# A change to a kernel

A Trainium2 kernel in raw Bass. Each change is traced through the code before it is run; then its result is given, and at the end why.

## The inputs

From the reference program:

~~~python
kernel_name = 'mk_prb_d1_jaxref_r4_e408e8'
_drawn_inputs = setup_inputs
def setup_inputs(seed: int=0):
    np.random.seed(seed)
    _w = jnp.asarray
    def _L0_attn_setup():
        import jax, jax.numpy as jnp
        import numpy as np
        EPS = 0.0001
        key = jax.random.key(seed)
        ks = jax.random.split(key, 8)
        B, S, D, N = (4, 1024, 256, 64)
        return {'tokens': jax.random.normal(ks[0], (B, S, D), dtype=jnp.float32), 'norm_w': jnp.ones((D,), dtype=jnp.float32), 'W_in': jax.random.normal(ks[1], (N, D), dtype=jnp.float32) * (1.0 / np.sqrt(D)), 'b_in': jax.random.normal(ks[2], (N,), dtype=jnp.float32) * 0.02, 'W_out': jax.random.normal(ks[3], (D, N), dtype=jnp.float32) * (1.0 / np.sqrt(N)), 'b_out': jax.random.normal(ks[4], (D,), dtype=jnp.float32) * 0.02, 'W_skip': jax.random.normal(ks[5], (D, D), dtype=jnp.float32) * (1.0 / np.sqrt(D)), 'b_skip': jax.random.normal(ks[6], (D,), dtype=jnp.float32) * 0.02, 'log_decay': jnp.zeros((N,), dtype=jnp.float32)}
    _L0_attn_in = _L0_attn_setup()
    def _L0_ffn_setup():
        import jax, jax.numpy as jnp
        import numpy as np
        B, S, H, I, E = (2, 1024, 256, 128, 8)
        key = jax.random.key(seed)
        ks = jax.random.split(key, 5)
        scale_h = 1.0 / np.sqrt(H)
        scale_i = 1.0 / np.sqrt(I)
        return {'hidden_states': jax.random.normal(ks[0], (B, S, H), dtype=jnp.float32), 'gate_w': jax.random.normal(ks[1], (E, H), dtype=jnp.float32) * scale_h, 'w_gate': jax.random.normal(ks[2], (E, I, H), dtype=jnp.float32) * scale_h, 'w_up': jax.random.normal(ks[3], (E, I, H), dtype=jnp.float32) * scale_h, 'w_down': jax.random.normal(ks[4], (E, H, I), dtype=jnp.float32) * scale_i}
    _L0_ffn_in = _L0_ffn_setup()
    _d = {'L0_attn_tokens': _L0_attn_in['tokens'], 'L0_attn_norm_w': _L0_attn_in['norm_w'], 'L0_attn_W_in': _L0_attn_in['W_in'], 'L0_attn_b_in': _L0_attn_in['b_in'], 'L0_attn_W_out': _L0_attn_in['W_out'], 'L0_attn_b_out': _L0_attn_in['b_out'], 'L0_attn_W_skip': _L0_attn_in['W_skip'], 'L0_attn_b_skip': _L0_attn_in['b_skip'], 'L0_attn_log_decay': _L0_attn_in['log_decay'], 'L0_ffn_gate_w': _L0_ffn_in['gate_w'], 'L0_ffn_w_gate': _L0_ffn_in['w_gate'], 'L0_ffn_w_up': _L0_ffn_in['w_up'], 'L0_ffn_w_down': _L0_ffn_in['w_down']}
    _x0 = _d['L0_attn_tokens']
    _d['L0_attn_tokens'] = jax.random.normal(jax.random.fold_in(jax.random.key(seed), 1), (2, 2048, 256), dtype=_x0.dtype)
    del _x0
    return _d
def setup_inputs(seed=0):
    import zlib
    import numpy as np
    out = dict(_drawn_inputs(seed))
    spreads = {'L0_attn_norm_w': (1.0, 0.2), 'L0_attn_log_decay': (0.0, 0.485)}
    factors = {'L0_attn_b_in': 3.839, 'L0_attn_b_out': 7.522, 'L0_attn_b_skip': 7.031}
    for name, (base, spread) in spreads.items():
        noise = np.random.default_rng([zlib.crc32(name.encode()), seed]).standard_normal(out[name].shape)
        drawn = base * np.exp(spread * noise) if base else spread * noise
        out[name] = jnp.asarray(drawn.astype(out[name].dtype))
    for name, factor in factors.items():
        out[name] = (out[name] * factor).astype(out[name].dtype)
    return out
~~~

## The kernel

This version passes the check below.

~~~python
from contextlib import ExitStack
import concourse.bass as bass
import numpy as np
from concourse import mybir
F32 = mybir.dt.float32
F32R = mybir.dt.float32r
BF16 = mybir.dt.bfloat16
I32 = mybir.dt.int32
ALU = mybir.AluOpType
ACT = mybir.ActivationFunctionType
AX = mybir.AxisListType.X
P = 128
LN_EPS = 1e-5
RMS_EPS = 1e-4
def program(nc, tokens, w_tok_t, norm_w, w_out_t, b_in, b_out, b_skip, log_decay, w_gate_up_t, w_down_t, out):
    TOKENS, D = tokens.shape
    BATCHES = 2
    SEQ = TOKENS // BATCHES
    N = w_out_t.shape[0]
    E = w_down_t.shape[1]
    INNER = w_down_t.shape[0]
    DC = D // P
    PROJ = w_tok_t.shape[1]
    STEPS = SEQ // P
    GROUPS = STEPS // 2
    GROUP_TILES = 2 * BATCHES
    REGION = TOKENS + P
    PAD_BLOCK = E * REGION
    ROW = 2 * D + 16
    ID_COL = 2 * D
    WEIGHT_COL = ID_COL + 1
    SETS = 3
    FULL_SLOTS = TOKENS // P
    SLOTS = FULL_SLOTS + E
    RING = 8
    NO_TOKEN = 1 << 20
    PADS = SLOTS
    assert BATCHES * N == P and INNER == P and DC == 2 and PROJ == D + E + N and FULL_SLOTS % RING == 0 and E % RING == 0
    with ExitStack() as ctx:
        def sb(name, shape, dt=F32):
            return ctx.enter_context(nc.sbuf_tensor(name, shape, dt))
        def sem(name):
            return ctx.enter_context(nc.semaphore(name))
        def sems(name, n):
            return [sem(f"{name}{i}") for i in range(n)]
        table = nc.dram_tensor("expert_rows", [PAD_BLOCK + P, ROW], F32).ap()
        ident = sb("ident", [P, P])
        before = sb("before", [P, P], BF16)
        ones = sb("ones", [P, P], BF16)
        rev = sb("rev", [P, E])
        ebase = sb("ebase", [P, E])
        ones_e = sb("ones_e", [P, E])
        restart = sb("restart", [P, E, GROUP_TILES + 1], BF16)
        slot_no = sb("slot_no", [P, FULL_SLOTS])
        slot_row = sb("slot_row", [P, FULL_SLOTS])
        token_ids = sb("token_ids", [P, GROUPS * GROUP_TILES], I32)
        minus_half = sb("minus_half", [P, 2 * GROUP_TILES])
        pad_rows = sb("pad_rows", [P, ROW])
        w_tok = sb("w_tok", [P, DC, PROJ])
        nw = sb("nw", [P, DC])
        w_out = [sb(f"w_out{b}", [P, D]) for b in range(BATCHES)]
        bias_in = sb("bias_in", [P, PROJ])
        bias = sb("bias", [P, PROJ], F32R)
        ones_r = sb("ones_r", [P, P], F32R)
        decay = sb("decay", [P, 1])
        w_gu = sb("w_gu", [P, E * DC * 2 * INNER])
        w_dn = sb("w_dn", [P, E * D])
        nothing = sb("nothing", [P, 1])
        func_set = sb("func_set", [P, 1])
        x_all = sb("x_all", [P, GROUPS * GROUP_TILES, D])
        stats = [sb(f"stats{h}", [P, GROUP_TILES, 6]) for h in range(SETS)]
        mean_var = [sb(f"mean_var{h}", [P, GROUP_TILES, 2]) for h in range(SETS)]
        pow_in = [sb(f"pow_in{h}", [P, 2, GROUP_TILES]) for h in range(SETS)]
        pow_out = [sb(f"pow_out{h}", [P, 2, GROUP_TILES]) for h in range(SETS)]
        res_scale = [sb(f"res_scale{h}", [P, GROUP_TILES]) for h in range(SETS)]
        res_bias = [sb(f"res_bias{h}", [P, GROUP_TILES]) for h in range(SETS)]
        half_inv_rms = [sb(f"half_inv_rms{h}", [P, GROUP_TILES]) for h in range(SETS)]
        xT = [sb(f"xT{k}", [P, DC, BATCHES, P]) for k in range(2)]
        logits = [sb(f"logits{h}", [P, GROUP_TILES, E]) for h in range(SETS)]
        inputs = [sb(f"inputs{h}", [P, GROUP_TILES, N]) for h in range(SETS)]
        state = [sb(f"state{k}", [P, P]) for k in range(2)]
        res = [sb(f"res{h}", [P, GROUP_TILES, D]) for h in range(SETS)]
        row = [sb(f"row{h}", [P, GROUP_TILES, ROW]) for h in range(SETS)]
        top = sb("top", [P, GROUP_TILES])
        top_true = sb("top_true", [P, GROUP_TILES])
        tanh_top = sb("tanh_top", [P, GROUP_TILES])
        is_top = sb("is_top", [P, GROUP_TILES, E])
        cand = sb("cand", [P, GROUP_TILES, E])
        first = sb("first", [P, GROUP_TILES])
        chosen = sb("chosen", [P, E, GROUP_TILES + 1], BF16)
        counted = sb("counted", [P, E, GROUP_TILES + 1], BF16)
        at_all = sb("at_all", [P, E, GROUP_TILES])
        at_own = sb("at_own", [P, E, GROUP_TILES])
        place_f = sb("place_f", [P, GROUP_TILES])
        place = [sb(f"place{h}", [P, GROUP_TILES], I32) for h in range(SETS)]
        count = sb("count", [P, E])
        count_i = sb("count_i", [P, E], I32)
        full_i = sb("full_i", [P, E], I32)
        full = sb("full", [P, E])
        full_end = sb("full_end", [P, E])
        done_e = sb("done_e", [P, FULL_SLOTS, E])
        done_f = sb("done_f", [P, FULL_SLOTS, E])
        slot_e = sb("slot_e", [P, FULL_SLOTS])
        slot_f = sb("slot_f", [P, FULL_SLOTS])
        slot_a = sb("slot_a", [P, FULL_SLOTS])
        slot_b = sb("slot_b", [P, FULL_SLOTS])
        first_row = sb("first_row", [P, SLOTS + E], I32)
        expert_of = sb("expert_of", [P, SLOTS], I32)
        block_in = [sb(f"block_in{u}", [P, ROW]) for u in range(RING)]
        bT = [sb(f"bT{u}", [P, DC * P]) for u in range(2)]
        silu = [sb(f"silu{u}", [P, INNER]) for u in range(2)]
        act = [sb(f"act{u}", [P, INNER]) for u in range(2)]
        aT = [sb(f"aT{u}", [P, P]) for u in range(2)]
        result = [sb(f"result{u}", [P, D]) for u in range(RING)]
        banks = ctx.enter_context(nc.psum_tensor("banks", [P, 8, 512], F32))
        bank = [banks[:, i, :] for i in range(8)]
        ps_xT = bank[0:2]
        ps_y = bank[2:6]
        ps_uT = bank[6]
        ps_rank = bank[7]
        ps_bT, ps_gu, ps_aT, ps_dn = bank[0:2], bank[2:4], bank[4:6], bank[6:8]
        s_x = sems("x_loaded", SETS)
        s_wtok, s_wout, s_bias, s_nw, s_decay, s_wgu, s_wdn = (
            sem(f"{n}_loaded") for n in ("w_tok", "w_out", "bias", "norm_w", "decay", "w_gate_up", "w_down"))
        s_set = sem("pool_setup")
        s_const = sem("constants_ready")
        s_wready = sem("weights_ready")
        s_bias0 = sem("bias_rows_zeroed")
        s_aset = sem("decay_tanh_and_bias_rounded")
        s_stats = sem("stats_ready")
        s_pow = sem("powers_ready")
        s_coef = sem("coefficients_ready")
        s_xr = sem("normalised_ready")
        s_psxT = sem("transposed_in_psum")
        s_xT = sem("transposed_ready")
        s_y = sem("projected")
        s_lu = sem("logits_and_inputs_ready")
        s_uT = sem("inputs_transposed")
        s_scan = sem("states_ready")
        s_wo = sem("states_projected")
        s_base = sem("base_ready")
        s_res = sem("residual_ready")
        s_top = sem("top_ready")
        s_tanh = sem("tanh_ready")
        s_ch = sem("chosen_ready")
        s_rank = sem("ranks_ready")
        s_go = sem("pool_goes_on")
        s_place = sem("places_ready")
        s_sent = sems("rows_sent", SETS)
        s_free = sem("rows_free")
        s_v = sem("vector_order")
        s_cnt = sem("counts_in_psum")
        s_tab = sem("slot_tables_ready")
        s_padblk = sem("pad_block_written")
        s_pad = sem("padding_written")
        s_in = sems("block_loaded", RING)
        s_psbT = sem("block_transposed_in_psum")
        s_bT = sem("block_transposed")
        s_gu = sem("gate_up_ready")
        s_silu = sem("silu_ready")
        s_act = sem("act_ready")
        s_psaT = sem("act_transposed_in_psum")
        s_aT = sem("act_transposed")
        s_dn = sem("down_ready")
        s_r = sem("result_ready")
        s_out = sems("result_sent", RING)
        block = ctx.enter_context(nc.Block())
        SPARE_Y = 2 * BATCHES
        SPARE_XT = 2
        SPARE_SCAN = 1
        SPARE_BASE = 2 * BATCHES
        SPARE_FREE = SETS
        SPARE_RING = 2
        LOOPED = (GROUPS - 2) // SETS
        STEP_COUNT = 11
        assert GROUPS == SETS * LOOPED + 2
        def over_groups(eng, body):
            with eng.Fori(0, LOOPED) as it:
                for h in range(SETS):
                    body(it * SETS + h, it, h, 2)
            for h in range(2):
                body(SETS * LOOPED + h, LOOPED, h, 1 - h)
        def over_blocks(eng, stages, turn=None):
            most = max(lead for lead, _ in stages)
            if turn:
                turn(0, 2)
            for j in range(-most, 0):
                for lead, step in stages:
                    if j + lead >= 0:
                        step(0, j + lead)
            with eng.Fori(0, SLOTS // RING - 1) as i:
                if turn:
                    turn(i, RING + 2)
                for u in range(RING):
                    for lead, step in stages:
                        step(i, u + lead)
            if turn:
                turn(SLOTS // RING - 1, RING)
            for u in range(RING):
                for lead, step in stages:
                    if u + lead < RING:
                        step(SLOTS // RING - 1, u + lead)
        @block.sync
        def _(sp):
            def load_x(g, it, h):
                if not (isinstance(it, int) and it == 0):
                    sp.wait_ge(s_x[h], 32 * it)
                for b in range(BATCHES):
                    src = tokens[bass.ds(g * 2 * P + b * SEQ, 2 * P), :].rearrange("(k p) d -> p k d", p=P)
                    dst = x_all[:, bass.ds(g * GROUP_TILES, GROUP_TILES), :].rearrange(
                        "p (k b) d -> p b k d", b=BATCHES)[:, b]
                    sp.dma_start(dst, src).then_inc(s_x[h], 16)
            sp.sem_inc(s_free, SPARE_FREE)
            load_x(0, 0, 0)
            sp.dma_start(w_tok[:, :, :], w_tok_t.rearrange("(c p) n -> p c n", p=P)).then_inc(s_wtok, 16)
            sp.dma_start(nw[:, :], norm_w).then_inc(s_nw, 16)
            load_x(1, 0, 1)
            for b in range(BATCHES):
                sp.dma_start(w_out[b][b * N:(b + 1) * N, :], w_out_t).then_inc(s_wout, 16)
            load_x(2, 0, 2)
            for g in range(SETS, GROUPS):
                load_x(g, g // SETS, g % SETS)
            sp.dma_start(w_gu[:, :], w_gate_up_t.rearrange("p e n -> p (e n)")).then_inc(s_wgu, 16)
            sp.dma_start(w_dn[:, :], w_down_t.rearrange("p e n -> p (e n)")).then_inc(s_wdn, 16)
            sp.wait_ge(s_const, 2)
            sp.dma_start(table[PAD_BLOCK:PAD_BLOCK + P, :], pad_rows[:, :]).then_inc(s_padblk, 16)
            def rows_sent(g, it, h, left):
                if left == 2:
                    sp.wait_ge(s_sent[h], (it + 1) * 16 * GROUP_TILES)
                    sp.sem_inc(s_free, 1)
            over_groups(sp, rows_sent)
            def first_rows(i):
                regs = [sp.alloc_register(f"first_row{i if isinstance(i, int) else ''}_{u}") for u in range(RING)]
                sp.load(regs, first_row[0:1, bass.ds(i * RING, RING)])
                return [bass.RuntimeValue.of_register_unchecked(r, min_val=0, max_val=PAD_BLOCK) for r in regs]
            sp.wait_ge(s_tab, 1)
            for h in range(SETS):
                sp.wait_ge(s_sent[h], 16 * GROUP_TILES * len(range(h, GROUPS, SETS)))
            sp.wait_ge(s_padblk, 16)
            def load_blocks(i, reused):
                for u, r in enumerate(first_rows(i)):
                    if reused:
                        sp.wait_ge(s_out[u], i * 16)
                    sp.dma_start(block_in[u][:, :], table[bass.ds(r, P), :]).then_inc(s_in[u], 16)
            load_blocks(0, False)
            for r in first_rows(SLOTS // RING):
                sp.dma_start(table[bass.ds(r, P), :], pad_rows[:, :]).then_inc(s_pad, 16)
            with sp.Fori(1, FULL_SLOTS // RING) as i:
                load_blocks(i, True)
            sp.wait_ge(s_pad, 16 * E)
            with sp.Fori(FULL_SLOTS // RING, SLOTS // RING) as i:
                load_blocks(i, True)
            for u in range(RING):
                sp.wait_ge(s_out[u], 16 * (SLOTS // RING))
        @block.gpsimd
        def _(pool):
            pool.memset(minus_half[:, :], -0.5).then_inc(s_set, 1)
            pool.memset(ident[:, :], 0.0).then_inc(s_set, 1)
            pool.memset(before[:, :], 1.0).then_inc(s_set, 1)
            pool.wait_ge(s_set, 3)
            pool.affine_select(out=ident[:, :], in_=ident[:, :], compare_op=ALU.not_equal, fill=1.0, base=0,
                               pattern=[[-1, P]], channel_multiplier=1).then_inc(s_set, 1)
            pool.affine_select(out=before[:, :], in_=before[:, :], compare_op=ALU.is_gt, fill=0.0, base=0,
                               pattern=[[1, P]], channel_multiplier=-1).then_inc(s_set, 1)
            pool.memset(ones[:, :], 1.0)
            pool.memset(ones_e[:, :], 1.0)
            pool.wait_ge(s_set, 5)
            pool.memset(state[1][:, P - 1:P], 0.0)
            pool.memset(restart[:, :, 1:], 1.0)
            pool.memset(restart[:, :, 0:1], 0.0)
            pool.memset(counted[:, :, GROUP_TILES:], 0.0)
            iota = dict(allow_small_or_imprecise_dtypes=True)
            pool.iota(rev[:, :], pattern=[[-1, E]], base=E, channel_multiplier=0, **iota)
            pool.iota(ebase[:, :], pattern=[[REGION, E]], base=0, channel_multiplier=0, **iota)
            pool.iota(token_ids[:, :], pattern=[[2 * P, GROUPS], [P, 2], [SEQ, BATCHES]], base=0,
                      channel_multiplier=1)
            for h in range(SETS):
                pool.memset(row[h][:, :, WEIGHT_COL + 1:ROW], 0.0)
            pool.iota(slot_no[:, :], pattern=[[1, FULL_SLOTS]], base=0, channel_multiplier=0, **iota)
            pool.iota(slot_row[:, :], pattern=[[P, FULL_SLOTS]], base=0, channel_multiplier=0, **iota)
            pool.iota(expert_of[:, FULL_SLOTS:SLOTS], pattern=[[1, E]], base=0, channel_multiplier=0).then_inc(s_const, 1)
            pool.memset(pad_rows[:, 0:ID_COL], 0.0)
            pool.memset(pad_rows[:, ID_COL + 1:ROW], 0.0)
            pool.memset(pad_rows[:, ID_COL:ID_COL + 1].bitcast(I32), NO_TOKEN).then_inc(s_const, 1)
            def powers(g, h):
                pool.wait_ge(s_stats, g + 1)
                pool.tensor_tensor(pow_out[h][:, :, :], pow_in[h][:, :, :],
                                   minus_half[:, :].rearrange("p (a t) -> p a t", a=2), ALU.pow).then_inc(s_pow, 1)
            powers(0, 0)
            powers(1, 1)
            def group(g, it, h, left):
                if left == 2:
                    powers(g + 2, (h + 2) % SETS)
                pool.wait_ge(s_place, g + 1)
                for t in range(GROUP_TILES):
                    pool.wait_ge(s_base, g * GROUP_TILES + t + 1 + SPARE_BASE)
                    pool.sem_inc(s_go, 1)
                    pool.indirect_dma_start(table, bass.IndirectOffsetOnAxis(place[h][:, t:t + 1], 0),
                                            row[h][:, t, :], None).then_inc(s_sent[h], 16)
            over_groups(pool, group)
            def send(i, u):
                pool.wait_ge(s_r, i * RING + u + 1 + SPARE_RING)
                pool.sem_inc(s_go, 1)
                pool.indirect_dma_start(
                    out, bass.IndirectOffsetOnAxis(block_in[u][:, ID_COL:ID_COL + 1].bitcast(I32), 0),
                    result[u][:, :], None, bounds_check=TOKENS - 1, oob_is_err=False).then_inc(s_out[u], 16)
            with pool.Fori(0, SLOTS // RING) as i:
                for u in range(RING):
                    send(i, u)
        @block.scalar
        def _(a):
            a.dma_start(decay[0:N, :], log_decay.rearrange("(n o) -> n o", o=1)).then_inc(s_decay, 16)
            a.dma_start(decay[N:2 * N, :], log_decay.rearrange("(n o) -> n o", o=1)).then_inc(s_decay, 16)
            one_row = lambda v: v.rearrange("(o n) -> o n", o=1)
            a.wait_ge(s_bias0, 1)
            for r in (0, P // 2):
                a.dma_start(bias_in[r:r + 1, 0:D], one_row(b_out)).then_inc(s_bias, 16)
                a.dma_start(bias_in[r + 1:r + 2, 0:D], one_row(b_skip)).then_inc(s_bias, 16)
                a.dma_start(bias_in[r:r + 1, D + E:PROJ], one_row(b_in)).then_inc(s_bias, 16)
            a.wait_ge(s_const, 1)
            a.activation(func_set[:, :], minus_half[:, 0:1], ACT.Silu)
            a.wait_ge(s_decay, 32)
            a.activation(decay[:, :], decay[:, :], ACT.Tanh, scale=0.5).then_inc(s_aset, 1)
            a.wait_ge(s_bias, 16 * 6)
            a.activation(bias[:, :], bias_in[:, :], ACT.Copy).then_inc(s_aset, 1)
            a.sem_inc(s_xT, SPARE_XT)
            a.sem_inc(s_bT, SPARE_RING)
            a.sem_inc(s_aT, SPARE_RING)
            def copy_xT(s, k):
                a.wait_ge(s_psxT, s + 1)
                a.wait_ge(s_y, (s - 1) * BATCHES + SPARE_Y)
                a.activation(xT[k][:, :, :, :].rearrange("p c b n -> p (c b n)"), ps_xT[k][:, :],
                             ACT.Copy).then_inc(s_xT, 1)
            def copy_lu(s, h, k):
                a.wait_ge(s_y, (s + 1) * BATCHES + SPARE_Y)
                tiles = slice(BATCHES * k, BATCHES * (k + 1))
                y = banks[:, 2 + 2 * k:4 + 2 * k, :]
                a.activation(logits[h][:, tiles, :], y[:, :, D:D + E], ACT.Copy)
                a.activation(inputs[h][:, tiles, :], y[:, :, D + E:PROJ], ACT.Copy).then_inc(s_lu, 1)
            def residual(g, h, k):
                if k == 0:
                    a.wait_ge(s_coef, g + 1)
                for t in range(k * BATCHES, (k + 1) * BATCHES):
                    ins = a.activation(res[h][:, t, :], x_all[:, bass.ds(g * GROUP_TILES + t, 1), :].rearrange(
                        "p o d -> p (o d)"), ACT.Identity, bias=res_bias[h][:, t:t + 1],
                        scale=res_scale[h][:, t:t + 1])
                ins.then_inc(s_res, 1)
            copy_xT(0, 0)
            copy_xT(1, 1)
            copy_lu(0, 0, 0)
            def group(g, it, h, left):
                residual(g, h, 0)
                copy_lu(g * 2 + 1, h, 1)
                if left:
                    copy_xT(g * 2 + 2, 0)
                residual(g, h, 1)
                a.wait_ge(s_top, g + 1)
                a.activation(tanh_top[:, :], top_true[:, :], ACT.Tanh).then_inc(s_tanh, 1)
                if left:
                    copy_lu(g * 2 + 2, (h + 1) % SETS, 0)
                    copy_xT(g * 2 + 3, 1)
            over_groups(a, group)
            def copy_bT(i, u):
                a.wait_ge(s_psbT, i * RING + u + 1)
                a.wait_ge(s_gu, i * RING + u - 1 + SPARE_RING)
                a.activation(bT[u % 2][:, :], ps_bT[u % 2][:, 0:DC * P], ACT.Copy).then_inc(s_bT, 1)
            def gate(i, u):
                a.wait_ge(s_gu, i * RING + u + 1 + SPARE_RING)
                a.wait_ge(s_act, i * RING + u - 1 + SPARE_RING)
                a.activation(silu[u % 2][:, :], ps_gu[u % 2][:, 0:INNER], ACT.Silu,
                             scale=block_in[u % RING][:, WEIGHT_COL:WEIGHT_COL + 1]).then_inc(s_silu, 1)
            def copy_aT(i, u):
                a.wait_ge(s_psaT, i * RING + u + 1)
                a.wait_ge(s_dn, i * RING + u - 1 + SPARE_RING)
                a.activation(aT[u % 2][:, :], ps_aT[u % 2][:, 0:P], ACT.Copy).then_inc(s_aT, 1)
            over_blocks(a, [(3, copy_bT), (2, gate), (1, copy_aT)])
        @block.tensor
        def _(pe):
            pe.sem_inc(s_y, SPARE_Y)
            pe.sem_inc(s_gu, SPARE_RING)
            pe.sem_inc(s_dn, SPARE_RING)
            def transpose_x(s, h, k):
                pe.wait_ge(s_xr, s + 1)
                pe.wait_ge(s_xT, s - 1 + SPARE_XT)
                for c in range(DC):
                    for b in range(BATCHES):
                        ins = pe.transpose(ps_xT[k][:, (c * BATCHES + b) * P:(c * BATCHES + b + 1) * P],
                                           row[h][:, 2 * k + b, c * P:(c + 1) * P], ident[:, :])
                ins.then_inc(s_psxT, 1)
            def project(s, k):
                pe.wait_ge(s_xT, s + 1 + SPARE_XT)
                for b in range(BATCHES):
                    pe.wait_ge(s_base, (s - 2) * BATCHES + b + 1 + SPARE_BASE)
                    y = ps_y[2 * k + b][:, 0:PROJ]
                    pe.matmul(y, ones_r[:, :], bias[:, :], start=True, stop=False)
                    for c in range(DC):
                        ins = pe.matmul(y, xT[k][:, c, b, :], w_tok[:, c, :], start=False, stop=(c == DC - 1))
                    ins.then_inc(s_y, 1)
            def transpose_u(s, h, k):
                pe.wait_ge(s_lu, s + 1)
                pe.wait_ge(s_scan, s + SPARE_SCAN)
                pe.transpose(ps_uT[:, 0:P], inputs[h][:, 2 * k:2 * k + 2, :].rearrange("p b n -> p (b n)"), ident[:, :]).then_inc(s_uT, 1)
            def project_states(s, k):
                pe.wait_ge(s_scan, s + 1 + SPARE_SCAN)
                for b in range(BATCHES):
                    pe.matmul(ps_y[2 * k + b][:, 0:D], state[k][:, :], w_out[b][:, :], start=False, stop=True,
                              skip_group_check=True).then_inc(s_wo, 1)
            pe.wait_ge(s_const, 1)
            transpose_x(0, 0, 0)
            transpose_x(1, 0, 1)
            pe.wait_ge(s_wready, 1)
            pe.wait_ge(s_wout, 16 * BATCHES)
            project(0, 0)
            def group(g, it, h, left):
                transpose_u(g * 2, h, 0)
                project(g * 2 + 1, 1)
                if left:
                    transpose_x(g * 2 + 2, (h + 1) % SETS, 0)
                project_states(g * 2, 0)
                transpose_u(g * 2 + 1, h, 1)
                if left:
                    project(g * 2 + 2, 0)
                pe.wait_ge(s_ch, g + 1)
                ranks = ps_rank[:, 0:E * GROUP_TILES].rearrange("p (e t) -> p e t", e=E)
                pe.matmul(ranks, before[:, :], chosen[:, :, 1:], start=True, stop=False)
                pe.matmul(ranks, ones[:, :], counted[:, :, 0:GROUP_TILES], start=False, stop=True).then_inc(s_rank, 1)
                if left:
                    transpose_x(g * 2 + 3, (h + 1) % SETS, 1)
                project_states(g * 2 + 1, 1)
            over_groups(pe, group)
            pe.wait_ge(s_place, GROUPS)
            pe.matmul(ps_rank[:, 0:E], ones[:, :], counted[:, :, GROUP_TILES], start=True, stop=True).then_inc(s_cnt, 1)
            pe.wait_ge(s_tab, 1)
            pe.wait_ge(s_wgu, 16)
            pe.wait_ge(s_wdn, 16)
            experts = []
            def load_experts(i, n):
                regs = [pe.alloc_register(f"experts{n}_{u}") for u in range(n)]
                pe.load(regs, expert_of[0:1, bass.ds(i * RING, n)])
                experts[:] = [bass.RuntimeValue.of_register_unchecked(r, min_val=0, max_val=E - 1) for r in regs]
            def transpose_block(i, u):
                pe.wait_ge(s_in[u % RING], i * 16 + (u // RING + 1) * 16)
                pe.wait_ge(s_bT, i * RING + u - 1 + SPARE_RING)
                for c in range(DC):
                    ins = pe.transpose(ps_bT[u % 2][:, c * P:(c + 1) * P], block_in[u % RING][:, c * P:(c + 1) * P],
                                       ident[:, :])
                ins.then_inc(s_psbT, 1)
            def gate_up(i, u):
                pe.wait_ge(s_bT, i * RING + u + 1 + SPARE_RING)
                pe.wait_ge(s_act, i * RING + u - 1 + SPARE_RING)
                for c in range(DC):
                    ins = pe.matmul(ps_gu[u % 2][:, 0:2 * INNER], bT[u % 2][:, c * P:(c + 1) * P],
                                    w_gu[:, bass.ds(experts[u] * (DC * 2 * INNER) + c * 2 * INNER, 2 * INNER)],
                                    start=(c == 0), stop=(c == DC - 1))
                ins.then_inc(s_gu, 1)
            def transpose_act(i, u):
                pe.wait_ge(s_act, i * RING + u + 1 + SPARE_RING)
                pe.wait_ge(s_aT, i * RING + u - 1 + SPARE_RING)
                pe.transpose(ps_aT[u % 2][:, 0:P], act[u % 2][:, :], ident[:, :]).then_inc(s_psaT, 1)
            def down(i, u):
                pe.wait_ge(s_aT, i * RING + u + 1 + SPARE_RING)
                pe.wait_ge(s_r, i * RING + u - 1 + SPARE_RING)
                pe.matmul(ps_dn[u % 2][:, 0:D], aT[u % 2][:, :], w_dn[:, bass.ds(experts[u] * D, D)],
                          start=True, stop=True).then_inc(s_dn, 1)
            over_blocks(pe, [(3, transpose_block), (2, gate_up), (1, transpose_act), (0, down)], load_experts)
        @block.vector
        def _(v):
            v.sem_inc(s_scan, SPARE_SCAN)
            v.sem_inc(s_base, SPARE_BASE)
            v.sem_inc(s_act, SPARE_RING)
            v.sem_inc(s_r, SPARE_RING)
            step = Step(v, s_v)
            def x_tile(g, t):
                return x_all[:, bass.ds(g * GROUP_TILES + t, 1), :].rearrange("p o d -> p (o d)")
            def statistics(g, it, h):
                v.wait_ge(s_x[h], it * 32 + 32)
                for t in range(GROUP_TILES):
                    ins = v.bn_stats(stats[h][:, t, :], x_tile(g, t))
                return step.mark(ins)
            def mean_variance(h, tiles):
                for t in tiles:
                    ins = v.bn_aggr(mean_var[h][:, t, :], stats[h][:, t, :])
                return ins
            def power_bases(h):
                v.tensor_scalar(pow_in[h][:, 0, :], mean_var[h][:, :, 1], 1.0 + RMS_EPS, LN_EPS * RMS_EPS,
                                ALU.mult, ALU.add)
                v.tensor_scalar(pow_in[h][:, 1, :], mean_var[h][:, :, 1], LN_EPS, None, ALU.add).then_inc(s_stats, 1)
            def all_statistics(g, it, h):
                step.wait(statistics(g, it, h))
                v.memset(nothing[:, :], 0.0)
                step(mean_variance(h, range(GROUP_TILES)))
                power_bases(h)
            def normalise(g, h, k):
                if k == 0:
                    v.wait_ge(s_pow, g + 1)
                    v.wait_ge(s_free, g + 1 - SETS + SPARE_FREE)
                for t in range(k * BATCHES, (k + 1) * BATCHES):
                    ins = v.tensor_scalar(row[h][:, t, 0:D], x_tile(g, t), mean_var[h][:, t, 0:1],
                                          pow_out[h][:, 0, t:t + 1], ALU.subtract, ALU.mult)
                ins.then_inc(s_xr, 1)
            def coefficients(h):
                m = step.mark(v.tensor_tensor(half_inv_rms[h][:, :], pow_out[h][:, 0, :], pow_out[h][:, 1, :],
                                              ALU.mult))
                v.tensor_scalar(res_scale[h][:, :], pow_out[h][:, 1, :], 1.0, None, ALU.add)
                v.scalar_tensor_tensor(res_bias[h][:, :], mean_var[h][:, :, 0], -1.0, pow_out[h][:, 1, :],
                                       ALU.mult, ALU.mult).then_inc(s_coef, 1)
                return m
            def half_inverse_rms(h, m):
                step.wait(m)
                v.scalar_tensor_tensor(half_inv_rms[h][:, :], half_inv_rms[h][:, :], 0.5, pow_in[h][:, 0, :],
                                       ALU.mult, ALU.mult)
            def scan(s, k):
                v.wait_ge(s_uT, s + 1)
                v.tensor_tensor_scan(state[k][:, :], decay[:, 0:1].to_broadcast([P, P]), ps_uT[:, 0:P],
                                     state[1 - k][:, P - 1:P], ALU.mult, ALU.add).then_inc(s_scan, 1)
            def add_residual(g, h, k, b):
                v.wait_ge(s_res, g * 2 + k + 1)
                v.wait_ge(s_wo, (g * 2 + k) * BATCHES + b + 1)
                v.tensor_tensor(row[h][:, 2 * k + b, D:2 * D], ps_y[2 * k + b][:, 0:D], res[h][:, 2 * k + b, :],
                                ALU.add).then_inc(s_base, 1)
            def places(g, h):
                v.wait_ge(s_rank, g + 1)
                step(v.tensor_tensor(at_all[:, :, :], ps_rank[:, 0:E * GROUP_TILES].rearrange("p (e t) -> p e t", e=E),
                                     ebase[:, :].unsqueeze(2).to_broadcast([P, E, GROUP_TILES]), ALU.add))
                step(v.tensor_tensor(at_own[:, :, :], at_all[:, :, :], chosen[:, :, 1:], ALU.mult))
                step(v.tensor_reduce(place_f[:, :], at_own[:, :, :].rearrange("p e t -> p t e"), AX, ALU.add))
                v.tensor_copy(place[h][:, :], place_f[:, :]).then_inc(s_place, 1)
            v.memset(bias_in[:, :], 0.0).then_inc(s_bias0, 1)
            for b in range(BATCHES):
                v.memset(w_out[b][(1 - b) * N:(2 - b) * N, :], 0.0)
            v.memset(ones_r[:, :].bitcast(F32), 1.0)
            all_statistics(0, 0, 0)
            v.wait_ge(s_wtok, 16)
            v.wait_ge(s_nw, 16)
            for c in range(DC):
                for lo, hi in ((0, D), (D + E, PROJ)):
                    v.tensor_scalar(w_tok[:, c, lo:hi], w_tok[:, c, lo:hi], nw[:, c:c + 1], None, ALU.mult)
            v.wait_ge(s_aset, 2)
            v.tensor_scalar(decay[:, :], decay[:, :], 0.5, 0.5, ALU.mult, ALU.add)
            v.tensor_tensor(bias[P // 2:P, :], bias_in[P // 2:P, :], bias[P // 2:P, :].bitcast(F32),
                            ALU.subtract).then_inc(s_wready, 1)
            v.wait_ge(s_const, 1)
            normalise(0, 0, 0)
            normalise(0, 0, 1)
            half_inverse_rms(0, coefficients(0))
            all_statistics(1, 0, 1)
            before_groups = step.n
            def group(g, it, h, left):
                step.begin(g * STEP_COUNT + before_groups)
                next1, next2 = (h + 1) % SETS, (h + 2) % SETS
                by_tile = [P, GROUP_TILES, E]
                if left:
                    normalise(g + 1, next1, 0)
                scan(g * 2, 0)
                if left:
                    normalise(g + 1, next1, 1)
                    m_rms = coefficients(next1)
                if left == 2:
                    m_stats = statistics(g + 2, it + (h + 2) // SETS, next2)
                if left:
                    half_inverse_rms(next1, m_rms)
                v.wait_ge(s_lu, g * 2 + 2)
                m = step.mark(v.tensor_reduce(top[:, :], logits[h][:, :, :], AX, ALU.max))
                if left == 2:
                    step.wait(m_stats)
                    v.memset(nothing[:, :], 0.0)
                    mean_variance(next2, (0, 1))
                step.wait(m)
                v.tensor_tensor(top_true[:, :], top[:, :], half_inv_rms[h][:, :], ALU.mult).then_inc(s_top, 1)
                m = step.mark(v.tensor_tensor(is_top[:, :, :], logits[h][:, :, :],
                                              top[:, :].unsqueeze(2).to_broadcast(by_tile), ALU.is_ge))
                if left == 2:
                    m_mean = step.mark(mean_variance(next2, (2, 3)))
                step.wait(m)
                m = step.mark(v.tensor_tensor(cand[:, :, :], is_top[:, :, :], rev[:, :].unsqueeze(1).to_broadcast(by_tile),
                                              ALU.mult))
                v.tensor_copy(row[h][:, :, ID_COL].bitcast(I32), token_ids[:, bass.ds(g * GROUP_TILES, GROUP_TILES)])
                v.tensor_copy(chosen[:, :, 0:1], counted[:, :, GROUP_TILES:])
                step.wait(m)
                m = step.mark(v.tensor_reduce(first[:, :], cand[:, :, :], AX, ALU.max))
                if left == 2:
                    step.wait(m_mean)
                    power_bases(next2)
                step.wait(m)
                m = step.mark(v.tensor_tensor(chosen[:, :, 1:].rearrange("p e t -> p t e"),
                                              rev[:, :].unsqueeze(1).to_broadcast(by_tile),
                                              first[:, :].unsqueeze(2).to_broadcast(by_tile), ALU.is_equal))
                step.wait(m)
                v.tensor_tensor_scan(counted[:, :, :].rearrange("p e t -> p (e t)"),
                                     restart[:, :, :].rearrange("p e t -> p (e t)"),
                                     chosen[:, :, :].rearrange("p e t -> p (e t)"), 0.0,
                                     ALU.mult, ALU.add).then_inc(s_ch, 1)
                for b in range(BATCHES):
                    add_residual(g, h, 0, b)
                scan(g * 2 + 1, 1)
                v.wait_ge(s_tanh, g + 1)
                v.scalar_tensor_tensor(row[h][:, :, WEIGHT_COL], tanh_top[:, :], 1.0, half_inv_rms[h][:, :],
                                       ALU.add, ALU.mult)
                places(g, h)
                for b in range(BATCHES):
                    add_residual(g, h, 1, b)
                assert left < 2 or step.n == STEP_COUNT, step.n
                step.skip(STEP_COUNT)
            over_groups(v, group)
            step.begin(GROUPS * STEP_COUNT + before_groups)
            v.wait_ge(s_cnt, 1)
            step(v.tensor_copy(count[:, :], ps_rank[:, 0:E]))
            v.tensor_tensor(first_row[:, PADS:PADS + E], count[:, :], ebase[:, :], ALU.add)
            step(v.tensor_copy(count_i[:, :], count[:, :]))
            step(v.tensor_scalar(full_i[:, :], count_i[:, :], 7, None, ALU.arith_shift_right))
            step(v.tensor_copy(full[:, :], full_i[:, :]))
            v.scalar_tensor_tensor(first_row[:, FULL_SLOTS:SLOTS], full[:, :], float(P), ebase[:, :], ALU.mult, ALU.add)
            step(v.tensor_tensor_scan(full_end[:, :], ones_e[:, :], full[:, :], 0.0, ALU.mult, ALU.add))
            by_slot = [P, FULL_SLOTS, E]
            step(v.tensor_tensor(done_e[:, :, :], slot_no[:, :].unsqueeze(2).to_broadcast(by_slot),
                                 full_end[:, :].unsqueeze(1).to_broadcast(by_slot), ALU.is_ge))
            v.tensor_reduce(slot_e[:, :], done_e[:, :, :], AX, ALU.add)
            step(v.tensor_tensor(done_f[:, :, :], done_e[:, :, :], full[:, :].unsqueeze(1).to_broadcast(by_slot),
                                 ALU.mult))
            v.scalar_tensor_tensor(slot_a[:, :], slot_e[:, :], float(REGION), slot_row[:, :], ALU.mult, ALU.add)
            step(v.tensor_reduce(slot_f[:, :], done_f[:, :, :], AX, ALU.add))
            v.tensor_scalar(expert_of[:, 0:FULL_SLOTS], slot_e[:, :], float(E - 1), None, ALU.min)
            step(v.scalar_tensor_tensor(slot_b[:, :], slot_f[:, :], -float(P), slot_a[:, :], ALU.mult, ALU.add))
            v.tensor_scalar(first_row[:, 0:FULL_SLOTS], slot_b[:, :], float(PAD_BLOCK), None,
                            ALU.min).then_inc(s_tab, 1)
            def product(i, u):
                v.wait_ge(s_silu, i * RING + u + 1)
                v.scalar_tensor_tensor(act[u % 2][:, :], ps_gu[u % 2][:, INNER:2 * INNER],
                                       block_in[u % RING][:, WEIGHT_COL:WEIGHT_COL + 1], silu[u % 2][:, :],
                                       ALU.mult, ALU.mult).then_inc(s_act, 1)
            def add_terms(i, u):
                v.wait_ge(s_dn, i * RING + u + 1 + SPARE_RING)
                v.tensor_tensor(result[u % RING][:, :], ps_dn[u % 2][:, 0:D], block_in[u % RING][:, D:2 * D],
                                ALU.add).then_inc(s_r, 1)
            over_blocks(v, [(2, product), (0, add_terms)])
class Step:
    def __init__(self, eng, sem):
        self.eng, self.sem, self.base, self.n = eng, sem, 0, 0
    def begin(self, base):
        self.base, self.n = base, 0
    def mark(self, ins):
        ins.then_inc(self.sem, 1)
        self.n += 1
        return self.base + self.n
    def wait(self, value):
        self.eng.wait_ge(self.sem, value)
    def __call__(self, ins):
        self.wait(self.mark(ins))
    def skip(self, n):
        if self.n < n:
            self.eng.sem_inc(self.sem, n - self.n)
def kernel(L0_attn_tokens, L0_attn_norm_w, L0_attn_W_in, L0_attn_b_in, L0_attn_W_out, L0_attn_b_out,
           L0_attn_W_skip, L0_attn_b_skip, L0_attn_log_decay, L0_ffn_gate_w, L0_ffn_w_gate, L0_ffn_w_up,
           L0_ffn_w_down):
    import concourse.bacc as bacc
    from concourse.bass_utils import run_bass_kernel_spmd
    B, S, D = L0_attn_tokens.shape
    E, I, _ = L0_ffn_w_gate.shape
    w_tok = np.concatenate([np.asarray(w).T for w in (L0_attn_W_skip, L0_ffn_gate_w, L0_attn_W_in)], axis=1)
    w_gu = np.stack([np.asarray(L0_ffn_w_gate), np.asarray(L0_ffn_w_up)], axis=1)
    w_gu = w_gu.reshape(E, 2, I, D // P, P).transpose(4, 0, 3, 1, 2).reshape(P, E, -1)
    arrays = {
        "tokens": np.asarray(L0_attn_tokens).reshape(B * S, D),
        "w_tok_t": w_tok,
        "norm_w": np.asarray(L0_attn_norm_w).reshape(D // P, P).T,
        "w_out_t": np.asarray(L0_attn_W_out).T,
        "b_in": L0_attn_b_in,
        "b_out": L0_attn_b_out,
        "b_skip": L0_attn_b_skip,
        "log_decay": L0_attn_log_decay,
        "w_gate_up_t": w_gu,
        "w_down_t": np.asarray(L0_ffn_w_down).transpose(2, 0, 1),
    }
    arrays = {name: np.ascontiguousarray(a) for name, a in arrays.items()}
    nc = bacc.Bacc("TRN2", target_bir_lowering=False, num_devices=1)
    args = {name: nc.dram_tensor(name, a.shape, F32, kind="ExternalInput").ap() for name, a in arrays.items()}
    out = nc.dram_tensor("out", (B * S, D), F32, kind="ExternalOutput").ap()
    program(nc, **args, out=out)
    r = run_bass_kernel_spmd(nc, [arrays], core_ids=[0])
    return r.results[0]["out"].reshape(B, S, D)
~~~

## The check

Each version is built for the chip and then run in the instruction-level simulator with its race detector on. The run must end, and the outputs must be finite and agree with the reference within bounds. A version can fail by a data race, a semaphore race, a deadlock, NaN or inf, wrong values, a read of memory that it has not written, or a refusal by the build. The simulator fills memory that was never written with NaN and refuses most reads of bytes that still belong to an earlier tile.

## Change 1, to the kernel above

~~~diff
--- before.py
+++ after.py
@@ -30,6 +30,7 @@
     ID_COL = 2 * D
     WEIGHT_COL = ID_COL + 1
     SETS = 3
+    Y_STEPS = 3
     FULL_SLOTS = TOKENS // P
     SLOTS = FULL_SLOTS + E
     RING = 8
@@ -114,10 +115,11 @@
         result = [sb(f"result{u}", [P, D]) for u in range(RING)]
         banks = ctx.enter_context(nc.psum_tensor("banks", [P, 8, 512], F32))
         bank = [banks[:, i, :] for i in range(8)]
-        ps_xT = bank[0:2]
-        ps_y = bank[2:6]
-        ps_uT = bank[6]
-        ps_rank = bank[7]
+        ps_xT = bank[0]
+        ps_uT = bank[7][:, 0:P]
+        ps_rank = bank[7][:, P:2 * P]
+        def y_bank(h, k):
+            return 1 + (2 * h + k) % Y_STEPS * BATCHES
         ps_bT, ps_gu, ps_aT, ps_dn = bank[0:2], bank[2:4], bank[4:6], bank[6:8]
         s_x = sems("x_loaded", SETS)
         s_wtok, s_wout, s_bias, s_nw, s_decay, s_wgu, s_wdn = (
@@ -168,7 +170,8 @@
         SPARE_Y = 2 * BATCHES
         SPARE_XT = 2
         SPARE_SCAN = 1
-        SPARE_BASE = 2 * BATCHES
+        SPARE_PLACE = 1
+        SPARE_BASE = Y_STEPS * BATCHES
         SPARE_FREE = SETS
         SPARE_RING = 2
         LOOPED = (GROUPS - 2) // SETS
@@ -291,7 +294,7 @@
             def group(g, it, h, left):
                 if left == 2:
                     powers(g + 2, (h + 2) % SETS)
-                pool.wait_ge(s_place, g + 1)
+                pool.wait_ge(s_place, g + 1 + SPARE_PLACE)
                 for t in range(GROUP_TILES):
                     pool.wait_ge(s_base, g * GROUP_TILES + t + 1 + SPARE_BASE)
                     pool.sem_inc(s_go, 1)
@@ -329,12 +332,12 @@
             def copy_xT(s, k):
                 a.wait_ge(s_psxT, s + 1)
                 a.wait_ge(s_y, (s - 1) * BATCHES + SPARE_Y)
-                a.activation(xT[k][:, :, :, :].rearrange("p c b n -> p (c b n)"), ps_xT[k][:, :],
+                a.activation(xT[k][:, :, :, :].rearrange("p c b n -> p (c b n)"), ps_xT[:, :],
                              ACT.Copy).then_inc(s_xT, 1)
             def copy_lu(s, h, k):
                 a.wait_ge(s_y, (s + 1) * BATCHES + SPARE_Y)
                 tiles = slice(BATCHES * k, BATCHES * (k + 1))
-                y = banks[:, 2 + 2 * k:4 + 2 * k, :]
+                y = banks[:, y_bank(h, k):y_bank(h, k) + BATCHES, :]
                 a.activation(logits[h][:, tiles, :], y[:, :, D:D + E], ACT.Copy)
                 a.activation(inputs[h][:, tiles, :], y[:, :, D + E:PROJ], ACT.Copy).then_inc(s_lu, 1)
             def residual(g, h, k):
@@ -381,54 +384,58 @@
             pe.sem_inc(s_dn, SPARE_RING)
             def transpose_x(s, h, k):
                 pe.wait_ge(s_xr, s + 1)
-                pe.wait_ge(s_xT, s - 1 + SPARE_XT)
+                pe.wait_ge(s_xT, s + SPARE_XT)
                 for c in range(DC):
                     for b in range(BATCHES):
-                        ins = pe.transpose(ps_xT[k][:, (c * BATCHES + b) * P:(c * BATCHES + b + 1) * P],
+                        ins = pe.transpose(ps_xT[:, (c * BATCHES + b) * P:(c * BATCHES + b + 1) * P],
                                            row[h][:, 2 * k + b, c * P:(c + 1) * P], ident[:, :])
                 ins.then_inc(s_psxT, 1)
-            def project(s, k):
+            def project(s, h, k):
                 pe.wait_ge(s_xT, s + 1 + SPARE_XT)
                 for b in range(BATCHES):
-                    pe.wait_ge(s_base, (s - 2) * BATCHES + b + 1 + SPARE_BASE)
-                    y = ps_y[2 * k + b][:, 0:PROJ]
+                    pe.wait_ge(s_base, (s - Y_STEPS) * BATCHES + b + 1 + SPARE_BASE)
+                    y = bank[y_bank(h, k) + b][:, 0:PROJ]
                     pe.matmul(y, ones_r[:, :], bias[:, :], start=True, stop=False)
                     for c in range(DC):
                         ins = pe.matmul(y, xT[k][:, c, b, :], w_tok[:, c, :], start=False, stop=(c == DC - 1))
                     ins.then_inc(s_y, 1)
-            def transpose_u(s, h, k):
+            def transpose_u(g, h, k):
+                s = g * 2 + k
                 pe.wait_ge(s_lu, s + 1)
                 pe.wait_ge(s_scan, s + SPARE_SCAN)
+                if k == 0:
+                    pe.wait_ge(s_place, g + SPARE_PLACE)
                 pe.transpose(ps_uT[:, 0:P], inputs[h][:, 2 * k:2 * k + 2, :].rearrange("p b n -> p (b n)"), ident[:, :]).then_inc(s_uT, 1)
-            def project_states(s, k):
+            def project_states(s, h, k):
                 pe.wait_ge(s_scan, s + 1 + SPARE_SCAN)
                 for b in range(BATCHES):
-                    pe.matmul(ps_y[2 * k + b][:, 0:D], state[k][:, :], w_out[b][:, :], start=False, stop=True,
+                    pe.matmul(bank[y_bank(h, k) + b][:, 0:D], state[k][:, :], w_out[b][:, :], start=False, stop=True,
                               skip_group_check=True).then_inc(s_wo, 1)
             pe.wait_ge(s_const, 1)
             transpose_x(0, 0, 0)
             transpose_x(1, 0, 1)
             pe.wait_ge(s_wready, 1)
             pe.wait_ge(s_wout, 16 * BATCHES)
-            project(0, 0)
+            project(0, 0, 0)
             def group(g, it, h, left):
-                transpose_u(g * 2, h, 0)
-                project(g * 2 + 1, 1)
+                transpose_u(g, h, 0)
+                project(g * 2 + 1, h, 1)
                 if left:
                     transpose_x(g * 2 + 2, (h + 1) % SETS, 0)
-                project_states(g * 2, 0)
-                transpose_u(g * 2 + 1, h, 1)
-                if left:
-                    project(g * 2 + 2, 0)
+                project_states(g * 2, h, 0)
+                transpose_u(g, h, 1)
+                if left:
+                    project(g * 2 + 2, (h + 1) % SETS, 0)
                 pe.wait_ge(s_ch, g + 1)
+                pe.wait_ge(s_scan, g * 2 + 2 + SPARE_SCAN)
                 ranks = ps_rank[:, 0:E * GROUP_TILES].rearrange("p (e t) -> p e t", e=E)
                 pe.matmul(ranks, before[:, :], chosen[:, :, 1:], start=True, stop=False)
                 pe.matmul(ranks, ones[:, :], counted[:, :, 0:GROUP_TILES], start=False, stop=True).then_inc(s_rank, 1)
                 if left:
                     transpose_x(g * 2 + 3, (h + 1) % SETS, 1)
-                project_states(g * 2 + 1, 1)
+                project_states(g * 2 + 1, h, 1)
             over_groups(pe, group)
-            pe.wait_ge(s_place, GROUPS)
+            pe.wait_ge(s_place, GROUPS + SPARE_PLACE)
             pe.matmul(ps_rank[:, 0:E], ones[:, :], counted[:, :, GROUP_TILES], start=True, stop=True).then_inc(s_cnt, 1)
             pe.wait_ge(s_tab, 1)
             pe.wait_ge(s_wgu, 16)
@@ -466,6 +473,7 @@
         @block.vector
         def _(v):
             v.sem_inc(s_scan, SPARE_SCAN)
+            v.sem_inc(s_place, SPARE_PLACE)
             v.sem_inc(s_base, SPARE_BASE)
             v.sem_inc(s_act, SPARE_RING)
             v.sem_inc(s_r, SPARE_RING)
@@ -516,7 +524,7 @@
             def add_residual(g, h, k, b):
                 v.wait_ge(s_res, g * 2 + k + 1)
                 v.wait_ge(s_wo, (g * 2 + k) * BATCHES + b + 1)
-                v.tensor_tensor(row[h][:, 2 * k + b, D:2 * D], ps_y[2 * k + b][:, 0:D], res[h][:, 2 * k + b, :],
+                v.tensor_tensor(row[h][:, 2 * k + b, D:2 * D], bank[y_bank(h, k) + b][:, 0:D], res[h][:, 2 * k + b, :],
                                 ALU.add).then_inc(s_base, 1)
             def places(g, h):
                 v.wait_ge(s_rank, g + 1)
@@ -576,6 +584,7 @@
                                               ALU.mult))
                 v.tensor_copy(row[h][:, :, ID_COL].bitcast(I32), token_ids[:, bass.ds(g * GROUP_TILES, GROUP_TILES)])
                 v.tensor_copy(chosen[:, :, 0:1], counted[:, :, GROUP_TILES:])
+                scan(g * 2 + 1, 1)
                 step.wait(m)
                 m = step.mark(v.tensor_reduce(first[:, :], cand[:, :, :], AX, ALU.max))
                 if left == 2:
@@ -592,7 +601,6 @@
                                      ALU.mult, ALU.add).then_inc(s_ch, 1)
                 for b in range(BATCHES):
                     add_residual(g, h, 0, b)
-                scan(g * 2 + 1, 1)
                 v.wait_ge(s_tanh, g + 1)
                 v.scalar_tensor_tensor(row[h][:, :, WEIGHT_COL], tanh_top[:, :], 1.0, half_inv_rms[h][:, :],
                                        ALU.add, ALU.mult)
~~~

### Trace

1. Hunks in order.
- Adds `Y_STEPS = 3`.
- PSUM: `ps_xT` becomes bank 0 alone. `ps_uT` is bank 7 columns 0:128 and `ps_rank` is bank 7 columns 128:256. `y_bank` picks banks 1, 3 or 5, plus b.
- Adds `SPARE_PLACE = 1`; `SPARE_BASE` goes from 4 to 6.
- Pool: the `s_place` wait gains the spare.
- ACT: `copy_xT` reads bank 0; `copy_lu` reads `y_bank`.
- PE: `transpose_x` waits `s + SPARE_XT`. `project` and `project_states` use `y_bank`. `transpose_u` takes g and waits on `s_place` when k is 0. An `s_scan` wait precedes the rank matmuls. The final `s_place` wait gains the spare.
- DVE: pre-increments `s_place`; `add_residual` reads `y_bank`; `scan(g * 2 + 1, 1)` moves ahead of `s_ch`.

2. Constants and banks. TOKENS 4096, STEPS 16, GROUPS 8, PROJ 328. Since g = 3·it + h, s = 2g + k = 6·it + 2h + k, so `(2 * h + k) % Y_STEPS` equals s mod 3. Python evaluates `%` before `*` here, left to right. Steps 0, 1, 2, 3 start at banks 1, 3, 5, 1, and step 15 (h 1, k 1) at bank 1. The look-ahead `(h + 1) % SETS` with k 0 gives step 2g+2: for h 2, s = 6·it + 6, bank 1, consistent. `copy_lu(g * 2 + 2, (h + 1) % SETS, 0)` passes the same h. All operands stay in banks 0 to 7, and 328 columns fit one bank.

3. Reuse of y banks. Can `project(s)` overwrite before step s−3 is read? The wait is (s−3)·2 + b + 1 + 6 = 2s + b + 1. For s 0 to 2 this is at most 6, which the spare meets. For s 3, b 0 it is 7, the first `add_residual` (step 0, b 0, bank 1). For s 15, b 1 it is 32, the 26th increment, which is step 12, b 1. `add_residual` order stays (g,0,0), (g,0,1), (g,1,0), (g,1,1). ACT's `copy_lu(s-3)` is covered through `s_lu` → `transpose_u` → `s_scan` → `s_wo` → `s_base`. Pool's `s_base` wait shifts with the same spare, to t + 7 for g 0. Closed.

4. Single `ps_xT`. `transpose_x(s)` waits `s_xT ≥ s + 2`, meaning s copies are done, including `copy_xT(s-1)`, the last reader of bank 0. For s 0 the spare of 2 meets it. `transpose_x(1, 0, 1)` needs 3, which comes from `copy_xT(0, 0)`; that waits `s_psxT ≥ 1` and `s_y ≥ 2`, met by the spare of 4. `transpose_x(2g+3)` needs `copy_xT(2g+2)`, and the earlier `project(g * 2 + 2, ...)` already waited for it. `transpose_x(2g+2)` needs `copy_xT(2g+1)`, already awaited by `project(2g+1)`. No overlap and no new cycle.

5. Shared bank 7. The Trainium skill, PSUM — Partial Sum Buffer, states that two engines on the same bank and quadrant collide even on disjoint columns, so the whole bank needs ordering.
- `transpose_u(g, h, 0)` waits `s_scan ≥ 2g + 1` (scan 2g−1 done) and `s_place ≥ g + 1`. The latter means `places(g-1)` is done, and its PSUM read is closed by `step(...)` before the `tensor_copy` that increments.
- `scan(2g)` waits `s_uT ≥ 2g + 1`.
- `transpose_u(g, h, 1)` waits `s_scan ≥ 2g + 2`, so scan 2g is done. `places(g-1)` was awaited earlier on PE.
- The rank matmuls wait `s_scan ≥ 2g + 3`, so scan 2g+1 is done.
- `places(g)` waits `s_rank ≥ g + 1`.
- The count matmul waits `s_place ≥ 9`: the spare plus eight groups.
The chain is total for g 0, 4 and 7. The rank group's two matmuls are adjacent, so no transpose clears its written bits midway.

6. Deadlock from the moved scan? `scan(2g+1)` waits for `transpose_u(g, h, 1)`. Ahead of it on PE are the following.
- `transpose_u(g, h, 0)` needs `places(g-1)`, in the previous DVE group.
- `project(2g+1)` needs the `add_residual` of step 2g−2, in the previous group.
- `transpose_x(2g+2)` needs `normalise(g + 1, next1, 0)`, earlier in this DVE group.
- `project_states(2g)` needs `scan(2g)`, also earlier.
- `s_lu ≥ 2g + 2` is already awaited by DVE above the moved line.
`project(2g+2)` needs step 2g−1 residuals, the end of group g−1. ACT's `s_top` wait is fed before the moved scan. Every dependency points backward.

7. The state buffers. The moved scan writes `state[1]`, and reads the last column of `state[0]`. Which PE instruction last read `state[1]`? `project_states(2g-1, h, 1)`, last in PE group g−1. `transpose_u(g, h, 1)` comes after it on PE, and DVE's `add_residual(g-1, h, 1, b)` waited on `s_wo` for it. Closed. The read of `state[0]` after `scan(2g)` is same-engine, but ordered through `s_scan ≥ 2g + 2` on PE and then `s_uT`. `scan(2g+2)` writes `state[0]` after `add_residual(g, h, 0, b)` waited for `project_states(2g)`. The scan carries no `step.mark`, so STEP_COUNT 11 holds.

8. New neighbours on DVE. Ahead of the scan is the copy `chosen[:, :, 0:1]` ← `counted[:, :, GROUP_TILES:]`, with no shared bytes. The later `counted` scan reads `chosen[:, :, 0:1]` after two `step.wait(m)` on later instructions, as before. At the old site, the weight write to `row[h]` follows `add_residual`, on disjoint columns. The removed line took only the `s_uT` wait, which moved with it. Writes to `chosen` in group g follow `places(g-1)`, which waited `s_rank`.

9. Semaphore races. `s_place` is pre-incremented on DVE at the start, like `s_scan` and `s_base`. It counts 1, then 2 to 9, all from one engine. Could Pool's wait for g + 2 be met early? Only `places(g)` brings the count there. PE's wait of 1 at g 0 is met by the spare alone. PE now sees `s_base` later by one step, so does anything lose cover?
- `res[h]` written by ACT `residual(g)` against DVE `add_residual(g-3)`: `s_coef ≥ g + 1` comes from group g−1, after it.
- `xT[k]` is guarded by `s_y`, unchanged.
- `inputs[h]` and `logits[h]` written by `copy_lu(2g)` follow `project(2g)`, which waits for step 2g−3 residuals in DVE group g−2. The readers are in group g−3, earlier on DVE, and `transpose_u` of group g−3 is upstream of those residuals.
All closed.

10. Phase change. `pe.wait_ge(s_tab, 1)` follows all DVE group work and the read of `count` from `ps_rank[:, 0:E]`. ACT's last `copy_lu` and `copy_xT` are upstream of that work. So banks 0 to 7 are free for `ps_bT` to `ps_dn`. The slices `ps_rank[:, 0:32]` and `ps_uT[:, 0:P]` lie inside their 128-column views and start on 4-byte boundaries.

11. Weighing. No fault follows from the steps. The riskiest new access is the rank matmul writing bank 7 while `scan(2g+1)` reads it, closed by `pe.wait_ge(s_scan, g * 2 + 2 + SPARE_SCAN)`. The reverse case is closed by `pe.wait_ge(s_place, g + SPARE_PLACE)`. The version is expected to pass.

Verdict before the run: it passes the check (chance of passing: 88 in 100).

### Result

The version passed the check.

## Why change 1 passed

A near version failed with a data race:

~~~text
PsumBankConflict: PSUM bank conflict (core 0): DVE READ(banks) and the earlier PE WRITE(banks) both use PSUM bank 7, partitions 0-31, and nothing orders them: the earlier instruction is PE instruction #36 and engine DVE is only synchronized with PE instructions through #28.
Prior Instruction I-1143 :  PE Matmult out=[dt.float32@banks_set+3712:[[4096, 128], [1, 32]]] in=[dt.bfloat16@counted_set:[[40, 128], [5, 8], [1, 4]], dt.bfloat16@ones_set:[[128, 128], [1, 128]]] start_tensor_calc=False stop_tensor_calc=True tile_size=(128, 128) tile_position=(0, 0)  update:S[ranks_ready]++1
[cut]
~~~

From that version to this one (the hunks that bear on the fault; 5 others are left out):

~~~diff
--- before.py
+++ after.py
@@ -415,13 +419,14 @@
             project(0, 0, 0)
             def group(g, it, h, left):
-                transpose_u(g * 2, h, 0)
+                transpose_u(g, h, 0)
                 project(g * 2 + 1, h, 1)
                 if left:
                     transpose_x(g * 2 + 2, (h + 1) % SETS, 0)
                 project_states(g * 2, h, 0)
-                transpose_u(g * 2 + 1, h, 1)
+                transpose_u(g, h, 1)
                 if left:
                     project(g * 2 + 2, (h + 1) % SETS, 0)
                 pe.wait_ge(s_ch, g + 1)
+                pe.wait_ge(s_scan, g * 2 + 2 + SPARE_SCAN)
                 ranks = ps_rank[:, 0:E * GROUP_TILES].rearrange("p (e t) -> p e t", e=E)
                 pe.matmul(ranks, before[:, :], chosen[:, :, 1:], start=True, stop=False)
@@ -579,4 +585,5 @@
                 v.tensor_copy(row[h][:, :, ID_COL].bitcast(I32), token_ids[:, bass.ds(g * GROUP_TILES, GROUP_TILES)])
                 v.tensor_copy(chosen[:, :, 0:1], counted[:, :, GROUP_TILES:])
+                scan(g * 2 + 1, 1)
                 step.wait(m)
                 m = step.mark(v.tensor_reduce(first[:, :], cand[:, :, :], AX, ALU.max))
@@ -595,5 +602,4 @@
                 for b in range(BATCHES):
                     add_residual(g, h, 0, b)
-                scan(g * 2 + 1, 1)
                 v.wait_ge(s_tanh, g + 1)
                 v.scalar_tensor_tensor(row[h][:, :, WEIGHT_COL], tanh_top[:, :], 1.0, half_inv_rms[h][:, :],
~~~

The weakest place is PSUM bank 7, which now holds both `ps_uT` (columns 0:128) and `ps_rank` (128:256). The Trainium skill, PSUM — Partial Sum Buffer, states that two engines on one bank and quadrant at once collide even on disjoint columns, and the message agrees. The old kernel kept the two in banks 6 and 7.

The message's write is the second rank matmul: offset 3712 = 7·512 + 128, 32 columns, incrementing `ranks_ready`. Counting PE instructions from 1, that matmul in group 0 is #36 and the transpose of step 1 into `ps_uT` is #28. The DVE reader is cut from the message. It is likely `scan(g * 2 + 1, 1)`, whose `s_uT` wait reaches #28 only.

In the near version that scan stood after the `s_ch` increment, and the rank matmuls waited on `s_ch` alone, so both were free to run together. In this version `pe.wait_ge(s_scan, g * 2 + 2 + SPARE_SCAN)` asks for 3 in group 0, the spare plus scans 0 and 1, so the matmuls start after the read completes. The scan also moved ahead of `s_ch`. Either edit alone: not run. The pass is a simulator result and settles nothing about the chip.

The trace in hindsight. Step 5 decided it: it ordered bank 7 as a whole and found the wait `s_scan ≥ 2g + 3` before the rank matmuls, and step 11 named that access as the riskiest. The near version's message names bank 7 and the rank matmul, so that risk was real. No step rested on left-out lines or a guess, and the trace named no fault. The pass confirms, in the simulator, step 6 (no cycle from the moved scan) and step 3 (bank rotation by s mod 3).

To carry over. When a change packs two PSUM tensors into one bank, list every access to that bank by every engine, disjoint columns included, and find a completion wait or a barrier between each pair on different engines that share a quadrant, reads against reads included.
